# A change to a kernel

A Trainium2 kernel in raw Bass. Each change is traced through the code before it is run; then its result is given, and at the end why.

## The inputs

From the reference program:

~~~python
kernel_name = 'mk_adj_resnorm_d4_adj_r2_1ef789'
~~~

The reference program's inputs, by name, type and shape:

~~~text
x: float32 [4096, 128]
adj: float32 [4096, 4096]
L0_gnn_W1: float32 [128, 128]
L0_gnn_f1: float32 [4096]
L0_gnn_W2: float32 [128, 128]
L0_gnn_f2: float32 [4096]
L1_gnn_weight: float32 [256, 128]
L2_gnn_W_msg: float32 [128, 128]
L2_gnn_b_msg: float32 [128]
L2_gnn_W_q: float32 [128, 128]
L2_gnn_W_k: float32 [128, 128]
L2_gnn_gate_bias: float32 []
L2_gnn_W_upd: float32 [256, 128]
L2_gnn_b_upd: float32 [128]
L2_gnn_ln_gamma: float32 [128]
L2_gnn_ln_beta: float32 [128]
L3_gnn_W: float32 [128, 128]
L3_gnn_b: float32 [128]
~~~

## The kernel

This version passes the check below. Parts that the changes do not touch are left out, as marked.

~~~python
from collections import namedtuple
from contextlib import ExitStack
import concourse.bass as bass
from concourse import mybir
P = 128
N = 4096
F = 128
NB = N // P
CH = 1024
NC = N // CH
CB = CH // P
SJ = 2
STEPS = NB // SJ
LOADS = 5
RING = 4
BANK = 512
HALVES = CH // BANK
HB = CB // HALVES
PASSES = 8
GATED = 6
AHEAD = 4
LONE_LOGITS = 5
A_EXP = 10
G_EXP = 12
Y_EXP = [3, -2, 0, -5, 5, 2, 5, 5]
Q_EXP, K_EXP = -3, 4
LN_EPS = 1e-5
RSQRT_GUESS = 0x5F3759DF
G_RING = 4
NEWTON = 3
ALU = mybir.AluOpType
ACT = mybir.ActivationFunctionType
AX = mybir.AxisListType.X
F32 = mybir.dt.float32
F16 = mybir.dt.float16
UP, DOWN = [0, 1, 2, 3], [3, 2, 1, 0]
ORDER = {0: UP, 1: UP, 2: DOWN, 3: UP, 4: DOWN, 5: UP, 6: UP, 7: UP, 8: DOWN}
WHOLE = (1, 7)
HALF = (2, 3, 4, 5, 8)
AHEAD_OF = (1, 2, 3, 4, 7)
LATE = (4,)
SAVED_IN = {(2, 0): 1, (3, 0): 1, (3, 1): 1, (2, 3): 2, (1, 3): 2, (0, 3): 2, (0, 2): 2, (1, 0): 3, (2, 1): 3,
            (3, 2): 3, (1, 2): 4, (0, 1): 4}
SQUARE_SLOTS = 4
GATED_ORDER = {0: [1, 2, 0, 3], 1: [0, 2, 3, 1], 2: [0, 1, 3, 2], 3: [0, 1, 2, 3]}
PER_CHUNK = {
    "rows": {0: 1, 1: 1, 2: 1, 3: 1, 4: 2, 5: 5, 6: 1, 7: 2, 8: 2},
    "x_T": {4: 1, 5: 1},
    "relu_z": {2: 1},
    "val": {1: 1, 3: 1, 4: 1, 5: 1, 6: 1},
    "nonlin": {6: 1, 7: 1, 8: 1},
    "swished": {7: 1, 8: 1},
    "resid": {6: 1, 8: 1},
    "ln": {4: 1, 5: 1, 6: 2, 8: 1},
    "msg": {5: 1},
    "qk": {5: 2},
}
def nth(stage, p, k, run=0):
    per = PER_CHUNK[stage]
    return NC * sum(n for q, n in per.items() if q < p) + per[p] * k + run + 1
OWN, BOTH, TAIL = "own", "own and next, step by step", "own, then next"
GROUP = STEPS // NC
Block = namedtuple("Block", "p k i j mode")
def blocks_of(p):
    o = ORDER[p]
    both, last = (BOTH, TAIL) if p in AHEAD_OF else (OWN, OWN)
    if p == GATED:
        at = [(k, j, OWN) for k in range(NC) for j in GATED_ORDER[k]]
# ... lines 69 to 95 left out
    first, last = {}, {}
    for n, x in enumerate(key):
        first.setdefault(x, n)
        last[x] = n
    return steps, [Unit(st, use, s, first[x] == n, last[x] == n) for n, ((st, use, s), x) in enumerate(zip(units, key))]
STREAM, UNITS = plan()
FIRST_USE, LAST_USE, SUM_DONE = {}, {}, {}
for _n, _u in enumerate(UNITS):
    FIRST_USE.setdefault(_u.step.n, _n)
    LAST_USE[_u.step.n] = _n
    SUM_DONE[_u.step.p, _u.step.k, _u.use] = _n
PLAIN_BEFORE = [sum(st.p != GATED for st in STREAM[:n]) for n in range(len(STREAM) + 1)]
GATED_FROM = PLAIN_BEFORE.index(PLAIN_BEFORE[-1] - sum(st.p > GATED for st in STREAM))
SQUARED = [st.n for st in STREAM if SAVED_IN.get((st.i, st.j0 * P // CH)) == st.p]
SQUARED_BEFORE = [sum(n < m for n in SQUARED) for m in range(len(STREAM) + 1)]
SAVED = sorted((p, k) for p, k, use in SUM_DONE if use == "next")
LAST_GATED = 10 + GATED
LENGTH = {0: 1, 1: 4, 2: 3, 3: 3, 4: 7, 5: 10, 6: 23, 7: 4, 8: 9, LAST_GATED: 14}
def timing(p, k):
    return LAST_GATED if (p, k) == (GATED, NC - 1) else p
def epilogues():
    out = [(0, k, k) for k in range(NC)]
    for p in range(1, PASSES + 1):
        for k in range(NC):
            q, kk, before = out[-1]
            out.append((p, k, max(SUM_DONE[p, k, "own"] + 1, before + LENGTH[timing(q, kk)])))
    return out[:-1]
EPILOGUES = epilogues()
def epilogue_by_unit():
    at = {}
    for p, k in SAVED:
        at.setdefault(SUM_DONE[p, k, "next"] + 1, []).append((p, k, "save"))
    for p, k, start in EPILOGUES:
        for t in range(LENGTH[timing(p, k)] + 1):
            at.setdefault(start + t, []).append((p, k, t))
    return at
DUE_AT = epilogue_by_unit()
THE_END = max(DUE_AT)
def build(nc, adj, x, xt, W1, f1, W2, f2, Wcat, W_msg, b_msg, W_qT, W_kT, gate_bias, W_upd, b_upd, ln_g,
          ln_b, W3, b3, out):
    with ExitStack() as ctx:
        def sb(name, shape, dt=F32):
            return ctx.enter_context(nc.sbuf_tensor(name, shape, dt))
        def sem(name):
            return ctx.enter_context(nc.semaphore(name))
# ... lines 141 to 145 left out
        x_rows = sb("x_rows", [P, NB, F])
        x_T = sb("x_T", [P, N])
        squares = sb("squares", [P, SQUARE_SLOTS, SJ * CH])
        qT_hi, qT_lo, kT_hi, kT_lo = [squares[:, t, :].bitcast(F16) for t in range(SQUARE_SLOTS)]
        gates = sb("gates", [P, G_RING, CH])
        z_T = sb("z_T", [P, CH])
        val = sb("val", [P, CB, F])
        tmp = sb("tmp", [P, CB, F])
        tmp_T = tmp[:, :, :].rearrange("p b f -> p (b f)")
        xn = sb("xn", [P, CB, F])
        xn_T = xn[:, :, :].rearrange("p b f -> p (b f)")
        bn = sb("bn", [P, CB, 6])
        moments = sb("moments", [P, CB, 2])
        stats = sb("stats", [P, 3, CB])
        ident = sb("ident", [P, P])
        w1, w2, w3 = sb("w1", [P, F]), sb("w2", [P, F]), sb("w3", [P, F])
        wcat, wupd = sb("wcat", [P, 2, F]), sb("wupd", [P, 2, F])
        wmsg, w_qk = sb("wmsg", [P, F]), sb("w_qk", [P, F])
        wqT, wkT = tmp[:, 0, :], tmp[:, 1, :]
        f1c, f2c = sb("f1c", [P, NB]), sb("f2c", [P, NB])
        bmsg, gbias, b3c = sb("bmsg", [P, 1]), sb("gbias", [P, 1]), sb("b3c", [P, 1])
        bupd, gam, bet = sb("bupd", [P, F]), sb("gam", [P, F]), sb("bet", [P, F])
        acc = ctx.enter_context(nc.psum_tensor("acc", [P, 2, CH], F32))
        spare = ctx.enter_context(nc.psum_tensor("spare", [P, CH], F32))
        rows = ctx.enter_context(nc.psum_tensor("rows", [P, CB, F], F32))
        s_small = sem("small_loaded")
        s_w1, s_x = sem("w1_loaded"), sem("x_loaded")
        s_xt = [sem(f"xt_loaded{i}") for i in range(NC)]
        s_a = [sem(f"a_loaded{i}") for i in range(LOADS)]
        s_id0, s_id = sem("ident_zero"), sem("ident_ready")
        s_ahi, s_alo, s_unit = sem("a_hi_ready"), sem("a_lo_ready"), sem("unit_multiplied")
        s_lg, s_pr = sem("logits_ready"), sem("probs_ready")
        s_sq = sem("diagonal_step_squared")
        s_save = sem("squares_to_save")
        s_stored = [sem(f"squares_stored{i}") for i in range(SQUARE_SLOTS)]
        s_g, s_glo = sem("gates_ready"), sem("g_lo_ready")
        s_ghi_act, s_ghi_dve = sem("g_hi_by_scalar"), sem("g_hi_by_vector")
        s_rows, s_xT = sem("rows_written"), sem("x_T_saved")
        s_zt, s_val, s_nl, s_sw = sem("z_T_ready"), sem("val_ready"), sem("nonlinearity_done"), sem("swish_done")
        s_res = sem("residual_added")
        s_bn, s_moments, s_var = sem("ln_bn"), sem("ln_moments"), sem("ln_var")
        s_scaled, s_ln = sem("ln_gain_applied"), sem("ln_done")
        s_guess, s_newton = sem("ln_guess"), sem("ln_newton")
        s_yhi, s_y = sem("y_hi_ready"), sem("y_ready")
        s_saved, s_zrelu = sem("next_sums_saved"), sem("z_T_relu_done")
        s_wqk_product, s_wqk = sem("w_qk_product"), sem("w_qk_ready")
        s_msg, s_qkhi, s_qk = sem("m_T_ready"), sem("qk_hi_ready"), sem("qk_ready")
        s_half, s_out, s_last_out = sem("half_of_last_multiplied"), sem("out_stored"), sem("last_halves_stored")
        saved_squares = nc.dram_tensor("saved_squares", (NC, STEPS, P, SJ, CH), F32, kind="Internal").ap()
        small = [(w2[:], W2), (w3[:], W3), (wmsg[:], W_msg), (wqT, W_qT),
                 (wkT, W_kT), (wcat[:, :, :], Wcat.rearrange("(t k) n -> k t n", t=2)),
                 (wupd[:, :, :], W_upd.rearrange("(t k) n -> k t n", t=2)), (f1c[:], f1), (f2c[:], f2),
                 (bmsg[:], b_msg.rearrange("(k a) -> k a", a=1)), (gbias[:], gate_bias.partition_broadcast(P)),
                 (bupd[:], b_upd.partition_broadcast(P)), (gam[:], ln_g.partition_broadcast(P)),
                 (bet[:], ln_b.partition_broadcast(P)), (b3c[:], b3.rearrange("(k a) -> k a", a=1))]
        SMALL = 16 * len(small)
        def blk(t, b):
            return t[:, b * P:(b + 1) * P]
        def over_blocks(v):
            return v[:, :].unsqueeze(1).to_broadcast([P, CB, F])
        def over_features(v):
            return v.unsqueeze(2).to_broadcast([P, CB, F])
        def normalised(p, k, run=0):
            return xn[:, :, :] if p == GATED and run == 0 else x_chunk(p, k)
        def x_chunk(p, k):
            i = ORDER[p][k]
            return x_rows[:, i * CB:(i + 1) * CB, :]
        def x_T_chunk(p, k):
            i = ORDER[p][k]
            return x_T[:, i * CH:(i + 1) * CH]
        def y_chunk(y, p, k):
            i = ORDER[p][k]
            return y[:, p % 2, i * CH:(i + 1) * CH]
        def flat(v):
            return v.rearrange("p b f -> p (b f)")
        def y_ready(p, j):
            return NC * p + ORDER[p].index(j) + 1
        def epilogue(stages, since, until):
            for n in range(since, until + 1):
                for p, k, t in DUE_AT.get(n, []):
                    for stage in stages.get(timing(p, k), {}).get(t, []):
                        stage(p, k)
            return max(since, until + 1)
        def freed(st):
            return LAST_USE[st.n - RING] + 1 if st.n >= RING else 0
        def loaded(st):
            return a_ring[:, st.n % LOADS, :, :]
        def slot(t, st):
            return t[:, st.n % RING, :, :]
        def half(v, h):
            return v[:, h * HB:(h + 1) * HB, :]
        def half_T(v, h):
            return v[:, h * BANK:(h + 1) * BANK]
        def last(stage, n):
            return nth(stage, PASSES, NC - 1) - 1 + n
        def part(i):
            return gates[:, i, :]
        def gated_index(st, s):
            return (st.n - GATED_FROM) * SJ + s
        def square_slot(st):
            return SQUARED_BEFORE[st.n] % SQUARE_SLOTS
        def diagonal(st):
            return st.i == st.j0 // CB
        def diagonals_before(st):
            return sum(diagonal(t) for t in STREAM[GATED_FROM:st.n])
        def high_by_vector(u):
            return diagonal(STREAM[GATED_FROM + u // SJ]) and u % SJ == 1
        def highs_by_vector(u):
            return sum(high_by_vector(v) for v in range(u))
        def slot_free(u):
            before = STREAM[GATED_FROM + u // SJ - RING]
            return LAST_USE[before.n] + 1 - (SJ - 1 - u % SJ if before.p == GATED else 0)
        def in_idle_sums(u):
            return u % NB >= LONE_LOGITS and (u - LONE_LOGITS) % 2 == 0
        def logits_of(u):
            return acc[:, (u // NB + 1) % 2, :] if in_idle_sums(u) else spare[:, :]
        def logits_before(u):
            v = u - 1
            while v >= 0 and in_idle_sums(v) != in_idle_sums(u):
                v -= 1
            return v if in_idle_sums(u) is False or v // NB == u // NB else -1
        def takes_over(p, k):
            return (p - 1, NC - 1 - k) in SAVED
        def back(p):
            return 2.0 ** -((G_EXP if p == GATED else A_EXP) + Y_EXP[p - 1])
        def buffers_free(eng, p, k):
            if p == PASSES and k:
                eng.wait_ge(s_ln, nth("ln", p, k - 1))
            else:
                eng.wait_ge(s_y, NC * p + k)
            if p in (4, 5) and (p, k) != (4, 0):
                q, kk = (p, k - 1) if k else (p - 1, NC - 1)
                eng.wait_ge(s_xT, nth("x_T", q, kk))
        def y_source(p, k):
            if p in (0, 2, 5, 7):
                return flat(rows[:, :, :])
            return flat(val[:, :, :]) if p in (1, 3) else flat(normalised(p, k, 1))
        block = ctx.enter_context(nc.Block())
        @block.sync
        def _(sp):
            def load(st):
                if st.n >= LOADS:
                    before = STREAM[st.n - LOADS]
                    if before.p == GATED:
                        sp.wait_ge(s_g, gated_index(before, SJ - 1) + 1)
                    else:
                        sp.wait_ge(s_alo, PLAIN_BEFORE[before.n] + 1)
                        if before.n in SQUARED:
                            sp.wait_ge(s_save, SQUARED_BEFORE[before.n] + 1)
                source = adj
                if st.p == GATED and not diagonal(st):
                    source = saved_squares
                    if st.n == GATED_FROM:
                        for t in range(SQUARE_SLOTS):
                            sp.wait_ge(s_stored[t], 16 * len(SQUARED) // SQUARE_SLOTS)
                sp.dma_start(loaded(st), source[st.i, st.j0 // SJ]).then_inc(s_a[st.n % LOADS], 16)
                if st.n >= LOADS and before.n in SQUARED:
                    sp.dma_start(saved_squares[before.i, before.j0 // SJ],
                                 squares[:, square_slot(before), :].rearrange("p (s c) -> p s c", s=SJ)
                                 ).then_inc(s_stored[square_slot(before)], 16)
            for ic in range(NC):
                sp.dma_start(x_T[:, ic * CH:(ic + 1) * CH], xt[:, ic * CH:(ic + 1) * CH]).then_inc(s_xt[ic], 16)
                load(STREAM[ic])
            for st in STREAM[NC:]:
                load(st)
            for h in range(HALVES):
                sp.wait_ge(s_ln, last("ln", h + 1))
                first = ORDER[PASSES][NC - 1] * CB + h * HB
                sp.dma_start(out[:, first:first + HB, :], x_rows[:, first:first + HB, :]).then_inc(s_last_out, 16)
            sp.wait_ge(s_out, 16 * (NC - 1))
            sp.wait_ge(s_last_out, 16 * HALVES)
        @block.tensor
        def _(pe):
            def transposes(source):
                for b in range(CB):
                    last = pe.transpose(rows[:, b, :], source(b), ident[:, :])
                last.then_inc(s_rows, 1)
            def by_node(*terms):
                for b in range(CB):
                    for t, (left, right) in enumerate(terms):
                        last = pe.matmul(rows[:, b, :], blk(left, b), right, start=(t == 0), stop=(t == len(terms) - 1))
                last.then_inc(s_rows, 1)
            def by_feature(weight, right):
                for h in range(HALVES):
                    last = pe.matmul(flat(rows[:, :, :])[:, h * BANK:(h + 1) * BANK], weight,
                                     right[:, h * BANK:(h + 1) * BANK], start=True, stop=True)
                last.then_inc(s_rows, 1)
            def project(p, k):
                if p == 0:
# ... lines 335 to 356 left out
            def swished_rows(p, k):
                pe.wait_ge(s_sw, nth("swished", p, k))
                transposes(lambda b: blk(xn_T, b))
            def x_transposes(p, k):
                pe.wait_ge(s_ln, nth("ln", p, k))
                transposes(lambda b: normalised(p, k)[:, b, :])
            def messages(p, k):
                pe.wait_ge(s_xT, nth("x_T", p, k))
                by_feature(wmsg[:], x_T_chunk(p, k))
            def query_key_weights(p, k):
                if k == 0:
                    pe.wait_ge(s_small, SMALL)
                    pe.matmul(spare[:, :F], wqT, wkT, start=True, stop=True).then_inc(s_wqk_product, 1)
            def queries(p, k):
                pe.wait_ge(s_msg, nth("msg", p, k))
                by_feature(w_qk[:], tmp_T)
            def message_rows(p, k):
                pe.wait_ge(s_qk, nth("qk", p, k, 1))
                transposes(lambda b: blk(tmp_T, b))
# ... lines 376 to 387 left out
            at = 0
            def product(unit, s, halves=range(HALVES)):
                st = unit.step
                y_pass = st.p - 1 if unit.use == "own" else st.p
# ... lines 392 to 401 left out
            def logit(u):
# ... lines 403 to 409 left out
                if j % CB == 0 and st.k == 0:
                    pe.wait_ge(s_qk, nth("qk", 5, ORDER[5].index(j // CB), 1 if u == 0 else 0))
                if u % NB == 0 and st.k:
                    pe.wait_ge(s_qk, nth("qk", 5, ORDER[5].index(st.i), 1))
                for t, (k, q) in enumerate([(kT_hi, qT_hi), (kT_hi, qT_lo), (kT_lo, qT_hi)]):
                    for h in range(HALVES):
# ... lines 416 to 442 left out
            def half_step(t, h):
                unit = UNITS[t - GROUP]
                if h == 0:
                    pe.wait_ge(s_alo, PLAIN_BEFORE[unit.step.n] + 1)
                for s in range(SJ):
                    mm = product(unit, s, [h])
                return mm
            def project_half(h):
                pe.wait_ge(s_zt, NC * PASSES - 1 + h + 1)
                pe.matmul(half_T(flat(rows[:, :, :]), h), w3[:], half_T(z_T, h), start=True,
                          stop=True).then_inc(s_rows, 1)
            def swished_half(h):
                pe.wait_ge(s_sw, last("swished", h + 1))
                for b in range(h * HB, (h + 1) * HB):
                    mm = pe.transpose(rows[:, b, :], blk(xn_T, b), ident[:, :])
                mm.then_inc(s_rows, 1)
# ... lines 459 to 468 left out
        def _(act):
            act.dma_start(w1[:], W1).then_inc(s_w1, 16)
            def evacuate(p, k):
                if not takes_over(p, k):
                    act.wait_ge(s_unit, SUM_DONE[p, k, "own"] + 1)
                    buffers_free(act, p, k)
                    act.activation(z_T[:, :], acc[:, k % 2, :], ACT.Copy, scale=back(p)).then_inc(s_zt, 1)
            def save_sums(p, k):
                i = ORDER[p][k]
                act.wait_ge(s_unit, SUM_DONE[p, k, "next"] + 1)
                act.wait_ge(s_zt, NC * (p - 1) + k + 1)
                act.activation(part(i), spare[:, :], ACT.Copy, scale=back(p + 1)).then_inc(s_saved, 1)
            def relu_z(p, k):
                act.wait_ge(s_zt, NC * (p - 1) + k + 1)
                act.activation(z_T[:, :], z_T[:, :], ACT.Relu).then_inc(s_zrelu, 1)
            def y_high(p, k):
                if p in (0, 2, 5, 7):
                    act.wait_ge(s_rows, nth("rows", p, k, PER_CHUNK["rows"][p] - 1))
                elif p in (1, 3):
                    act.wait_ge(s_val, nth("val", p, k))
                else:
                    act.wait_ge(s_ln, nth("ln", p, k, PER_CHUNK["ln"][p] - 1))
                act.activation(y_chunk(y_hi, p, k), y_source(p, k), ACT.Copy, scale=2.0 ** Y_EXP[p]).then_inc(s_yhi, 1)
            def save_x_T(p, k):
                act.wait_ge(s_rows, nth("rows", p, k, 1))
                act.activation(x_T_chunk(p, k), flat(rows[:, :, :]), ACT.Copy).then_inc(s_xT, 1)
            def save_m_T(p, k):
                act.wait_ge(s_rows, nth("rows", p, k, 2))
                act.activation(tmp_T, flat(rows[:, :, :]), ACT.Identity, bias=bmsg[:, 0:1]).then_inc(s_msg, 1)
            def save_w_qk(p, k):
                if k == 0:
                    act.wait_ge(s_wqk_product, 1)
                    act.activation(w_qk[:], spare[:, :F], ACT.Copy).then_inc(s_wqk, 1)
            def qk_high(run, dst, exp):
                def go(p, k):
                    i = ORDER[p][k]
                    if k == 0 and not run:
                        for t in range(SQUARE_SLOTS):
                            act.wait_ge(s_stored[t], 16 * len(SQUARED) // SQUARE_SLOTS)
                    if run:
                        act.wait_ge(s_rows, nth("rows", p, k, 3))
                    else:
                        act.wait_ge(s_msg, nth("msg", p, k))
                    act.activation(dst[:, i * CH:(i + 1) * CH], flat(rows[:, :, :]) if run else tmp_T, ACT.Copy,
                                   scale=2.0 ** exp).then_inc(s_qkhi, 1)
                return go
            def relu(p, k):
                act.wait_ge(s_val, nth("val", p, k))
                act.activation(val[:, :, :], val[:, :, :], ACT.Relu).then_inc(s_nl, 1)
            def sigmoid(p, k):
                act.wait_ge(s_rows, nth("rows", p, k))
                act.activation(tmp_T, flat(rows[:, :, :]), ACT.Sigmoid, bias=b3c[:, 0:1]).then_inc(s_nl, 1)
            stages = {
                0: {0: [y_high]},
                1: {0: [evacuate], 1: [save_w_qk], 2: [y_high]},
                2: {0: [evacuate, relu_z], 2: [y_high]},
                3: {0: [evacuate], 2: [y_high]},
                4: {0: [evacuate], 5: [y_high], 7: [save_x_T]},
                5: {0: [evacuate], 5: [save_x_T], 6: [save_m_T], 7: [qk_high(0, kT_hi, K_EXP)],
                    8: [qk_high(1, qT_hi, Q_EXP)], 9: [y_high]},
                6: {1: [evacuate], 6: [relu], 23: [y_high]},
                7: {0: [evacuate], 2: [sigmoid], 3: [y_high]},
                8: {0: [evacuate], 2: [sigmoid]},
                LAST_GATED: {0: [evacuate], 3: [relu], 14: [y_high]},
            }
            for p in AHEAD_OF:
                stages[p]["save"] = [save_sums]
            at = 0
            def split_high(st):
                act.wait_ge(s_a[st.n % LOADS], 16 * (st.n // LOADS + 1))
                if st.n >= RING:
                    act.wait_ge(s_unit, freed(st))
                act.activation(slot(a_hi, st), loaded(st), ACT.Copy, scale=2.0 ** A_EXP).then_inc(s_ahi, 1)
                if st.n in SQUARED:
                    n = SQUARED_BEFORE[st.n]
                    if n >= SQUARE_SLOTS:
                        act.wait_ge(s_stored[square_slot(st)], 16 * (n // SQUARE_SLOTS))
                    act.activation(squares[:, square_slot(st), :].rearrange("p (s c) -> p s c", s=SJ), loaded(st),
                                   ACT.Square).then_inc(s_save, 1)
            def gate_high(u):
                if high_by_vector(u):
                    return
                st = STREAM[GATED_FROM + u // SJ]
                act.wait_ge(s_g, u + 1)
                act.wait_ge(s_unit, slot_free(u))
                act.activation(slot(a_hi, st)[:, u % SJ, :], gates[:, u % G_RING, :], ACT.Copy).then_inc(s_ghi_act, 1)
            def square(st):
                act.wait_ge(s_a[st.n % LOADS], 16 * (st.n // LOADS + 1))
                act.activation(loaded(st), loaded(st), ACT.Square).then_inc(s_sq, 1)
            for st in STREAM:
# ... lines 559 to 562 left out
                for s in range(SJ):
# ... lines 564 to 570 left out
                    act.activation(gates[:, u % G_RING, :], logits_of(u), ACT.Sigmoid, bias=gbias[:, 0:1],
                                   scale=2.0 ** -(Q_EXP + K_EXP) * F ** -0.5).then_inc(s_pr, 1)
                    if u >= 1:
                        gate_high(u - 1)
                    if s == SJ - 1 and u < NB * NC - 1 and diagonal(STREAM[st.n + 1]):
                        square(STREAM[st.n + 1])
                    if u == NB * NC - 1:
                        gate_high(u)
            epilogue(stages, at, THE_END)
            for h in range(HALVES):
                act.wait_ge(s_half, h + 1)
                if h == 0:
                    buffers_free(act, PASSES, NC - 1)
                act.activation(half_T(z_T, h), half_T(acc[:, (NC - 1) % 2, :], h), ACT.Copy,
                               scale=back(PASSES)).then_inc(s_zt, 1)
                act.wait_ge(s_rows, last("rows", 1 if h == 0 else 3))
                act.activation(half_T(tmp_T, h), half_T(flat(rows[:, :, :]), h), ACT.Sigmoid,
                               bias=b3c[:, 0:1]).then_inc(s_nl, 1)
        @block.vector
        def _(dve):
            def take_over(p, k):
                if takes_over(p, k):
                    i = ORDER[p][k]
                    dve.wait_ge(s_unit, SUM_DONE[p, k, "own"] + 1)
                    buffers_free(dve, p, k)
                    dve.wait_ge(s_saved, SAVED.index((p - 1, ORDER[p - 1].index(i))) + 1)
                    dve.scalar_tensor_tensor(out=z_T[:, :], in0=acc[:, k % 2, :], scalar=back(p), in1=part(i),
                                             op0=ALU.mult, op1=ALU.add).then_inc(s_zt, 1)
            def y_low(p, k):
                dve.wait_ge(s_yhi, NC * p + k + 1)
                dve.scalar_tensor_tensor(out=y_chunk(y_lo, p, k), in0=y_source(p, k), scalar=2.0 ** Y_EXP[p],
                                         in1=y_chunk(y_hi, p, k), op0=ALU.mult, op1=ALU.subtract).then_inc(s_y, 1)
            def values(p, k):
                i = ORDER[p][k]
                dve.wait_ge(s_rows, nth("rows", p, k))
# ... lines 606 to 609 left out
                if p in (1, 3):
                    right, op = over_features((f1c if p == 1 else f2c)[:, i * CB:(i + 1) * CB]), ALU.mult
                elif p in (4, 5):
                    right, op = x_chunk(p, k), ALU.add
                else:
                    right, op = over_blocks(bupd), ALU.add
                dve.tensor_tensor(val[:, :, :], rows[:, :, :], right, op).then_inc(s_val, 1)
            def swish(p, k):
                dve.wait_ge(s_nl, nth("nonlin", p, k))
                dve.scalar_tensor_tensor(out=xn_T, in0=flat(rows[:, :, :]), scalar=b3c[:, 0:1], in1=tmp_T, op0=ALU.add,
                                         op1=ALU.mult).then_inc(s_sw, 1)
            def residual(p, k):
                if p == GATED:
                    dve.wait_ge(s_ln, nth("ln", p, k, 0))
                else:
                    dve.wait_ge(s_rows, nth("rows", p, k, 1))
                update = xn if p == GATED else rows
                dve.tensor_tensor(val[:, :, :], update[:, :, :], x_chunk(p, k), ALU.add).then_inc(s_res, 1)
            def moments_of(blocks, before):
                for b in blocks:
                    dve.bn_stats(bn[:, b, :], val[:, b, :]).then_inc(s_bn, 1)
                dve.wait_ge(s_bn, before + len(blocks))
                for b in blocks:
                    dve.bn_aggr(moments[:, b, :], bn[:, b, :]).then_inc(s_moments, 1)
            def rstd_of(blocks, moments_done, n):
                var, r, t = [stats[:, v, blocks[0]:blocks[-1] + 1] for v in range(3)]
                as_int = lambda v: v.bitcast(mybir.dt.int32)
                dve.wait_ge(s_moments, moments_done)
                dve.tensor_scalar(var, moments[:, blocks[0]:blocks[-1] + 1, 1], LN_EPS, None,
                                  ALU.add).then_inc(s_var, 1)
                dve.wait_ge(s_var, n)
                dve.tensor_scalar(as_int(r), as_int(var), -0.5, float(RSQRT_GUESS), ALU.mult,
                                  ALU.add).then_inc(s_guess, 1)
                dve.wait_ge(s_guess, n)
                for step in range(NEWTON):
                    done = 3 * (NEWTON * (n - 1) + step)
                    if step:
                        dve.wait_ge(s_newton, done)
                    dve.tensor_tensor(t, r, r, ALU.mult).then_inc(s_newton, 1)
                    dve.wait_ge(s_newton, done + 1)
                    dve.scalar_tensor_tensor(out=t, in0=t, scalar=-0.5, in1=var, op0=ALU.mult,
                                             op1=ALU.mult).then_inc(s_newton, 1)
                    dve.wait_ge(s_newton, done + 2)
                    dve.scalar_tensor_tensor(out=r, in0=t, scalar=1.5, in1=r, op0=ALU.add,
                                             op1=ALU.mult).then_inc(s_newton, 1)
            def ln_moments(run, ready, stage):
                def go(p, k):
                    dve.wait_ge(ready, nth(stage, p, k))
                    moments_of(range(CB), CB * (nth("ln", p, k, run) - 1))
                return go
            def ln_rstd(run):
                def go(p, k):
                    n = nth("ln", p, k, run)
                    rstd_of(range(CB), CB * n, n)
                return go
            def normalise_blocks(blocks, dst, n):
                dve.wait_ge(s_newton, 3 * NEWTON * n)
                for b in blocks:
                    op = dve.tensor_scalar(dst(b), val[:, b, :], moments[:, b, 0:1], stats[:, 1, b:b + 1], ALU.subtract,
                                           ALU.mult)
                op.then_inc(s_ln, 1)
            def normalise(run):
                def go(p, k):
                    normalise_blocks(range(CB), lambda b: normalised(p, k, run)[:, b, :], nth("ln", p, k, run))
                return go
            def normalise_affine(p, k):
                n = nth("ln", p, k, 0)
                dve.wait_ge(s_newton, 3 * NEWTON * n)
                for b in range(CB):
                    dve.scalar_tensor_tensor(out=xn[:, b, :], in0=val[:, b, :], scalar=moments[:, b, 0:1], in1=gam[:, :],
                                             op0=ALU.subtract, op1=ALU.mult).then_inc(s_scaled, 1)
                for b in range(CB):
                    dve.wait_ge(s_scaled, CB * (nth("resid", p, k) - 1) + b + 1)
                    op = dve.scalar_tensor_tensor(out=xn[:, b, :], in0=xn[:, b, :], scalar=stats[:, 1, b:b + 1],
                                                  in1=bet[:, :], op0=ALU.mult, op1=ALU.add)
                op.then_inc(s_ln, 1)
            def qk_low(run, hi, lo, exp):
                def go(p, k):
                    i = ORDER[p][k]
                    dve.wait_ge(s_qkhi, nth("qk", p, k, run))
                    dve.scalar_tensor_tensor(out=lo[:, i * CH:(i + 1) * CH],
                                             in0=flat(rows[:, :, :]) if run else tmp_T, scalar=2.0 ** exp,
                                             in1=hi[:, i * CH:(i + 1) * CH], op0=ALU.mult,
                                             op1=ALU.subtract).then_inc(s_qk, 1)
                return go
            stages = {
                0: {0: [y_low]},
                1: {0: [take_over], 1: [values], 2: [y_low]},
                2: {0: [take_over], 2: [y_low]},
                3: {0: [take_over], 1: [values], 2: [y_low]},
                4: {0: [take_over], 1: [values, ln_moments(0, s_val, "val"), ln_rstd(0), normalise(0)], 5: [y_low]},
                5: {0: [take_over], 1: [values], 2: [ln_moments(0, s_val, "val"), ln_rstd(0), normalise(0)],
                    7: [qk_low(0, kT_hi, kT_lo, K_EXP)], 8: [qk_low(1, qT_hi, qT_lo, Q_EXP)], 9: [y_low]},
                6: {5: [values], 8: [ln_moments(0, s_nl, "nonlin")], 10: [ln_rstd(0)], 12: [normalise_affine],
                    15: [residual], 17: [ln_moments(1, s_res, "resid")], 20: [ln_rstd(1)], 21: [normalise(1)],
                    23: [y_low]},
                7: {2: [swish], 3: [y_low]},
                8: {0: [take_over], 2: [swish], 4: [residual], 5: [ln_moments(0, s_res, "resid")], 6: [ln_rstd(0), normalise(0)]},
                LAST_GATED: {2: [values], 4: [ln_moments(0, s_nl, "nonlin")], 5: [ln_rstd(0)], 6: [normalise_affine],
                    8: [residual], 10: [ln_moments(1, s_res, "resid")], 11: [ln_rstd(1), normalise(1)], 14: [y_low]},
            }
            at = 0
            def split_low(st):
                dve.wait_ge(s_ahi, PLAIN_BEFORE[st.n] + 1)
                dve.scalar_tensor_tensor(out=slot(a_lo, st).rearrange("p s c -> p (s c)"),
                                         in0=loaded(st).rearrange("p s c -> p (s c)"), scalar=2.0 ** A_EXP,
                                         in1=slot(a_hi, st).rearrange("p s c -> p (s c)"), op0=ALU.mult,
                                         op1=ALU.subtract).then_inc(s_alo, 1)
            def gate_high(u):
                if high_by_vector(u):
                    st = STREAM[GATED_FROM + u // SJ]
                    dve.wait_ge(s_g, u + 1)
                    dve.wait_ge(s_unit, slot_free(u))
                    dve.tensor_copy(slot(a_hi, st)[:, u % SJ, :], gates[:, u % G_RING, :]).then_inc(s_ghi_dve, 1)
            def gate_low(u):
                st = STREAM[GATED_FROM + u // SJ]
                if high_by_vector(u):
                    dve.wait_ge(s_ghi_dve, highs_by_vector(u) + 1)
                else:
                    dve.wait_ge(s_ghi_act, u - highs_by_vector(u) + 1)
                dve.tensor_tensor(slot(a_lo, st)[:, u % SJ, :], gates[:, u % G_RING, :], slot(a_hi, st)[:, u % SJ, :],
                                  ALU.subtract).then_inc(s_glo, 1)
            for st in STREAM:
                if st.p != GATED:
# ... lines 734 to 736 left out
                for s in range(SJ):
# ... lines 738 to 744 left out
                    dve.scalar_tensor_tensor(out=gates[:, u % G_RING, :], in0=gates[:, u % G_RING, :],
                                             scalar=2.0 ** G_EXP, in1=loaded(st)[:, s, :], op0=ALU.mult,
                                             op1=ALU.mult).then_inc(s_g, 1)
                    if u >= 1:
                        gate_low(u - 1)
                    gate_high(u)
                    if u == NB * NC - 1:
                        gate_low(u)
            epilogue(stages, at, THE_END)
            def swish_half(h):
                dve.wait_ge(s_nl, last("nonlin", h + 1))
                dve.scalar_tensor_tensor(out=half_T(xn_T, h), in0=half_T(flat(rows[:, :, :]), h), scalar=b3c[:, 0:1],
                                         in1=half_T(tmp_T, h), op0=ALU.add, op1=ALU.mult).then_inc(s_sw, 1)
            def moments_half(h):
                dve.wait_ge(s_rows, last("rows", 2 if h == 0 else 4))
                dve.tensor_tensor(half(val, h), half(rows, h), half(x_chunk(PASSES, NC - 1), h),
                                  ALU.add).then_inc(s_res, 1)
                dve.wait_ge(s_res, last("resid", h + 1))
                moments_of(range(h * HB, (h + 1) * HB), CB * last("ln", 0) + h * HB)
            def rstd_half(h):
                rstd_of(range(h * HB, (h + 1) * HB), CB * last("ln", 0) + (h + 1) * HB, last("ln", h + 1))
            def normalise_half(h):
                first = ORDER[PASSES][NC - 1] * CB
                normalise_blocks(range(h * HB, (h + 1) * HB), lambda b: x_rows[:, first + b, :], last("ln", h + 1))
            swish_half(0)
            moments_half(0)
            swish_half(1)
            rstd_half(0)
            normalise_half(0)
            moments_half(1)
            rstd_half(1)
            normalise_half(1)
        @block.gpsimd
        def _(pool):
            pool.memset(ident[:, :], 0.0).then_inc(s_id0, 1)
            pool.wait_ge(s_id0, 1)
            pool.affine_select(out=ident[:, :], in_=ident[:, :], compare_op=ALU.not_equal, fill=1.0, base=0,
                               pattern=[[-1, P]], channel_multiplier=1).then_inc(s_id, 1)
            def store(p, k):
                i = ORDER[p][k]
                pool.wait_ge(s_ln, nth("ln", p, k))
                pool.dma_start(out[:, i * CB:(i + 1) * CB, :], x_chunk(p, k)).then_inc(s_out, 16)
            stages = {8: {6: [store]}}
            at = 0
            pool.wait_ge(s_alo, RING)
            for dst, src in small:
                pool.dma_start(dst, src).then_inc(s_small, 16)
            pool.wait_ge(s_alo, STEPS * NC)
            pool.dma_start(x_rows[:, :, :], x).then_inc(s_x, 16)
            epilogue(stages, at, THE_END)
def kernel(**inputs):
    import numpy as np
    import concourse.bacc as bacc
    from concourse.bass_utils import run_bass_kernel_spmd
    def columns(v):
        return np.ascontiguousarray(v.reshape(NB, P).T)
    adj = np.asarray(inputs["adj"])
    x = np.asarray(inputs["x"])
    laid_out = {
        "adj": np.ascontiguousarray(adj.reshape(NC, CH, STEPS, SJ, P).transpose(0, 2, 4, 3, 1)),
        "x": np.ascontiguousarray(x.reshape(NB, P, F).transpose(1, 0, 2)),
        "xt": np.ascontiguousarray(x.T),
        "W1": np.asarray(inputs["L0_gnn_W1"]), "f1": columns(np.asarray(inputs["L0_gnn_f1"])),
        "W2": np.asarray(inputs["L0_gnn_W2"]), "f2": columns(np.asarray(inputs["L0_gnn_f2"])),
        "Wcat": np.asarray(inputs["L1_gnn_weight"]),
        "W_msg": np.asarray(inputs["L2_gnn_W_msg"]), "b_msg": np.asarray(inputs["L2_gnn_b_msg"]),
        "W_qT": np.ascontiguousarray(np.asarray(inputs["L2_gnn_W_q"]).T),
        "W_kT": np.ascontiguousarray(np.asarray(inputs["L2_gnn_W_k"]).T),
        "gate_bias": np.asarray(inputs["L2_gnn_gate_bias"]).reshape(1),
        "W_upd": np.asarray(inputs["L2_gnn_W_upd"]), "b_upd": np.asarray(inputs["L2_gnn_b_upd"]),
        "ln_g": np.asarray(inputs["L2_gnn_ln_gamma"]), "ln_b": np.asarray(inputs["L2_gnn_ln_beta"]),
        "W3": np.asarray(inputs["L3_gnn_W"]), "b3": np.asarray(inputs["L3_gnn_b"]),
    }
    nc = bacc.Bacc("TRN2", target_bir_lowering=False, num_devices=1)
    arrays, args = {}, {}
    for name, a in laid_out.items():
        arrays[f"{name}_dram"] = a
        args[name] = nc.dram_tensor(f"{name}_dram", a.shape, mybir.dt.from_np(a.dtype), kind="ExternalInput").ap()
    args["out"] = nc.dram_tensor("out_dram", (P, NB, F), F32, kind="ExternalOutput").ap()
    build(nc, **args)
    r = run_bass_kernel_spmd(nc, [arrays], core_ids=[0])
    return np.ascontiguousarray(r.results[0]["out_dram"].transpose(1, 0, 2)).reshape(N, F)
~~~

## The check

Each version is built for the chip and then run in the instruction-level simulator with its race detector on. The run must end, and the outputs must be finite and agree with the reference within bounds. A version can fail by a data race, a semaphore race, a deadlock, NaN or inf, wrong values, a read of memory that it has not written, or a refusal by the build. The simulator fills memory that was never written with NaN and refuses most reads of bytes that still belong to an earlier tile. The race detector takes semaphore waits and drains, with what follows from them, as order. Queue order serves between TensorE's matmuls and transposes, except in the row-tile case below; on another engine it does not order a compute instruction's write after an earlier compute instruction's read, whatever the distance. It also counts as data races, when nothing orders them, two engines on one PSUM bank and 32-partition quadrant, reads included; two matmuls from different row tiles of one tiling mode into one bank and quadrant; and two Pool instructions in which different Q7 cores both read or both write the same 16 partitions, the cores being counted from each operand's start partition. A wait on an engine's compute instruction covers its earlier compute instructions. Most reads of SBUF or PSUM bytes last written under another tensor's name are refused, padding included.

## Change 1, to the kernel above

~~~diff
--- before.py
+++ after.py
@@ -25,9 +25,7 @@
 Y_EXP = [3, -2, 0, -5, 5, 2, 5, 5]
 Q_EXP, K_EXP = -3, 4
 LN_EPS = 1e-5
-RSQRT_GUESS = 0x5F3759DF
 G_RING = 4
-NEWTON = 3
 ALU = mybir.AluOpType
 ACT = mybir.ActivationFunctionType
 AX = mybir.AxisListType.X
@@ -51,6 +49,7 @@
     "nonlin": {6: 1, 7: 1, 8: 1},
     "swished": {7: 1, 8: 1},
     "resid": {6: 1, 8: 1},
+    "gain": {6: 2},
     "ln": {4: 1, 5: 1, 6: 2, 8: 1},
     "msg": {5: 1},
     "qk": {5: 2},
@@ -110,7 +109,7 @@
 SQUARED_BEFORE = [sum(n < m for n in SQUARED) for m in range(len(STREAM) + 1)]
 SAVED = sorted((p, k) for p, k, use in SUM_DONE if use == "next")
 LAST_GATED = 10 + GATED
-LENGTH = {0: 1, 1: 4, 2: 3, 3: 3, 4: 7, 5: 10, 6: 23, 7: 4, 8: 9, LAST_GATED: 14}
+LENGTH = {0: 1, 1: 4, 2: 3, 3: 3, 4: 8, 5: 10, 6: 23, 7: 4, 8: 9, LAST_GATED: 14}
 def timing(p, k):
     return LAST_GATED if (p, k) == (GATED, NC - 1) else p
 def epilogues():
@@ -157,6 +156,7 @@
         bn = sb("bn", [P, CB, 6])
         moments = sb("moments", [P, CB, 2])
         stats = sb("stats", [P, 3, CB])
+        minus_half = sb("minus_half", [P, CB])
         ident = sb("ident", [P, P])
         w1, w2, w3 = sb("w1", [P, F]), sb("w2", [P, F]), sb("w3", [P, F])
         wcat, wupd = sb("wcat", [P, 2, F]), sb("wupd", [P, 2, F])
@@ -184,8 +184,8 @@
         s_zt, s_val, s_nl, s_sw = sem("z_T_ready"), sem("val_ready"), sem("nonlinearity_done"), sem("swish_done")
         s_res = sem("residual_added")
         s_bn, s_moments, s_var = sem("ln_bn"), sem("ln_moments"), sem("ln_var")
-        s_scaled, s_ln = sem("ln_gain_applied"), sem("ln_done")
-        s_guess, s_newton = sem("ln_guess"), sem("ln_newton")
+        s_gain, s_ln = sem("ln_gain_applied"), sem("ln_done")
+        s_exponent, s_root, s_shift = sem("exponent_set"), sem("ln_inverse_root"), sem("ln_shift")
         s_yhi, s_y = sem("y_hi_ready"), sem("y_ready")
         s_saved, s_zrelu = sem("next_sums_saved"), sem("z_T_relu_done")
         s_wqk_product, s_wqk = sem("w_qk_product"), sem("w_qk_ready")
@@ -512,6 +512,16 @@
                     act.activation(dst[:, i * CH:(i + 1) * CH], flat(rows[:, :, :]) if run else tmp_T, ACT.Copy,
                                    scale=2.0 ** exp).then_inc(s_qkhi, 1)
                 return go
+            def normalise_blocks(blocks, dst, n):
+                act.wait_ge(s_shift, n)
+                for b in blocks:
+                    op = act.activation(dst(b), val[:, b, :], ACT.Identity, bias=stats[:, 2, b:b + 1],
+                                        scale=stats[:, 1, b:b + 1])
+                op.then_inc(s_ln, 1)
+            def normalise(run):
+                def go(p, k):
+                    normalise_blocks(range(CB), lambda b: normalised(p, k, run)[:, b, :], nth("ln", p, k, run))
+                return go
             def relu(p, k):
                 act.wait_ge(s_val, nth("val", p, k))
                 act.activation(val[:, :, :], val[:, :, :], ACT.Relu).then_inc(s_nl, 1)
@@ -523,13 +533,13 @@
                 1: {0: [evacuate], 1: [save_w_qk], 2: [y_high]},
                 2: {0: [evacuate, relu_z], 2: [y_high]},
                 3: {0: [evacuate], 2: [y_high]},
-                4: {0: [evacuate], 5: [y_high], 7: [save_x_T]},
-                5: {0: [evacuate], 5: [save_x_T], 6: [save_m_T], 7: [qk_high(0, kT_hi, K_EXP)],
+                4: {0: [evacuate], 4: [normalise(0)], 5: [y_high], 8: [save_x_T]},
+                5: {0: [evacuate], 4: [normalise(0)], 5: [save_x_T], 6: [save_m_T], 7: [qk_high(0, kT_hi, K_EXP)],
                     8: [qk_high(1, qT_hi, Q_EXP)], 9: [y_high]},
-                6: {1: [evacuate], 6: [relu], 23: [y_high]},
+                6: {1: [evacuate], 6: [relu], 10: [normalise(0)], 18: [normalise(1)], 21: [y_high]},
                 7: {0: [evacuate], 2: [sigmoid], 3: [y_high]},
-                8: {0: [evacuate], 2: [sigmoid]},
-                LAST_GATED: {0: [evacuate], 3: [relu], 14: [y_high]},
+                8: {0: [evacuate], 2: [sigmoid], 7: [normalise(0)]},
+                LAST_GATED: {0: [evacuate], 3: [relu], 6: [normalise(0)], 11: [normalise(1)], 12: [y_high]},
             }
             for p in AHEAD_OF:
                 stages[p]["save"] = [save_sums]
@@ -586,6 +596,9 @@
                 act.wait_ge(s_rows, last("rows", 1 if h == 0 else 3))
                 act.activation(half_T(tmp_T, h), half_T(flat(rows[:, :, :]), h), ACT.Sigmoid,
                                bias=b3c[:, 0:1]).then_inc(s_nl, 1)
+            first = ORDER[PASSES][NC - 1] * CB
+            for h in range(HALVES):
+                normalise_blocks(range(h * HB, (h + 1) * HB), lambda b: x_rows[:, first + b, :], last("ln", h + 1))
         @block.vector
         def _(dve):
             def take_over(p, k):
@@ -620,7 +633,7 @@
                                          op1=ALU.mult).then_inc(s_sw, 1)
             def residual(p, k):
                 if p == GATED:
-                    dve.wait_ge(s_ln, nth("ln", p, k, 0))
+                    dve.wait_ge(s_gain, nth("gain", p, k, 1))
                 else:
                     dve.wait_ge(s_rows, nth("rows", p, k, 1))
                 update = xn if p == GATED else rows
@@ -631,58 +644,25 @@
                 dve.wait_ge(s_bn, before + len(blocks))
                 for b in blocks:
                     dve.bn_aggr(moments[:, b, :], bn[:, b, :]).then_inc(s_moments, 1)
-            def rstd_of(blocks, moments_done, n):
-                var, r, t = [stats[:, v, blocks[0]:blocks[-1] + 1] for v in range(3)]
-                as_int = lambda v: v.bitcast(mybir.dt.int32)
+            def variance_of(blocks, moments_done, n):
                 dve.wait_ge(s_moments, moments_done)
-                dve.tensor_scalar(var, moments[:, blocks[0]:blocks[-1] + 1, 1], LN_EPS, None,
-                                  ALU.add).then_inc(s_var, 1)
-                dve.wait_ge(s_var, n)
-                dve.tensor_scalar(as_int(r), as_int(var), -0.5, float(RSQRT_GUESS), ALU.mult,
-                                  ALU.add).then_inc(s_guess, 1)
-                dve.wait_ge(s_guess, n)
-                for step in range(NEWTON):
-                    done = 3 * (NEWTON * (n - 1) + step)
-                    if step:
-                        dve.wait_ge(s_newton, done)
-                    dve.tensor_tensor(t, r, r, ALU.mult).then_inc(s_newton, 1)
-                    dve.wait_ge(s_newton, done + 1)
-                    dve.scalar_tensor_tensor(out=t, in0=t, scalar=-0.5, in1=var, op0=ALU.mult,
-                                             op1=ALU.mult).then_inc(s_newton, 1)
-                    dve.wait_ge(s_newton, done + 2)
-                    dve.scalar_tensor_tensor(out=r, in0=t, scalar=1.5, in1=r, op0=ALU.add,
-                                             op1=ALU.mult).then_inc(s_newton, 1)
+                dve.tensor_scalar(stats[:, 0, blocks[0]:blocks[-1] + 1], moments[:, blocks[0]:blocks[-1] + 1, 1], LN_EPS,
+                                  None, ALU.add).then_inc(s_var, 1)
             def ln_moments(run, ready, stage):
                 def go(p, k):
                     dve.wait_ge(ready, nth(stage, p, k))
                     moments_of(range(CB), CB * (nth("ln", p, k, run) - 1))
                 return go
-            def ln_rstd(run):
+            def ln_variance(run):
                 def go(p, k):
                     n = nth("ln", p, k, run)
-                    rstd_of(range(CB), CB * n, n)
+                    variance_of(range(CB), CB * n, n)
                 return go
-            def normalise_blocks(blocks, dst, n):
-                dve.wait_ge(s_newton, 3 * NEWTON * n)
-                for b in blocks:
-                    op = dve.tensor_scalar(dst(b), val[:, b, :], moments[:, b, 0:1], stats[:, 1, b:b + 1], ALU.subtract,
-                                           ALU.mult)
-                op.then_inc(s_ln, 1)
-            def normalise(run):
-                def go(p, k):
-                    normalise_blocks(range(CB), lambda b: normalised(p, k, run)[:, b, :], nth("ln", p, k, run))
-                return go
-            def normalise_affine(p, k):
-                n = nth("ln", p, k, 0)
-                dve.wait_ge(s_newton, 3 * NEWTON * n)
-                for b in range(CB):
-                    dve.scalar_tensor_tensor(out=xn[:, b, :], in0=val[:, b, :], scalar=moments[:, b, 0:1], in1=gam[:, :],
-                                             op0=ALU.subtract, op1=ALU.mult).then_inc(s_scaled, 1)
-                for b in range(CB):
-                    dve.wait_ge(s_scaled, CB * (nth("resid", p, k) - 1) + b + 1)
-                    op = dve.scalar_tensor_tensor(out=xn[:, b, :], in0=xn[:, b, :], scalar=stats[:, 1, b:b + 1],
-                                                  in1=bet[:, :], op0=ALU.mult, op1=ALU.add)
-                op.then_inc(s_ln, 1)
+            def gain_and_shift(p, k):
+                dve.wait_ge(s_ln, nth("ln", p, k, 0))
+                dve.tensor_tensor(xn[:, :, :], xn[:, :, :], over_blocks(gam), ALU.mult).then_inc(s_gain, 1)
+                dve.wait_ge(s_gain, nth("gain", p, k, 0))
+                dve.tensor_tensor(xn[:, :, :], xn[:, :, :], over_blocks(bet), ALU.add).then_inc(s_gain, 1)
             def qk_low(run, hi, lo, exp):
                 def go(p, k):
                     i = ORDER[p][k]
@@ -697,16 +677,16 @@
                 1: {0: [take_over], 1: [values], 2: [y_low]},
                 2: {0: [take_over], 2: [y_low]},
                 3: {0: [take_over], 1: [values], 2: [y_low]},
-                4: {0: [take_over], 1: [values, ln_moments(0, s_val, "val"), ln_rstd(0), normalise(0)], 5: [y_low]},
-                5: {0: [take_over], 1: [values], 2: [ln_moments(0, s_val, "val"), ln_rstd(0), normalise(0)],
+                4: {0: [take_over], 1: [values], 2: [ln_moments(0, s_val, "val"), ln_variance(0)], 6: [y_low]},
+                5: {0: [take_over], 1: [values], 2: [ln_moments(0, s_val, "val"), ln_variance(0)],
                     7: [qk_low(0, kT_hi, kT_lo, K_EXP)], 8: [qk_low(1, qT_hi, qT_lo, Q_EXP)], 9: [y_low]},
-                6: {5: [values], 8: [ln_moments(0, s_nl, "nonlin")], 10: [ln_rstd(0)], 12: [normalise_affine],
-                    15: [residual], 17: [ln_moments(1, s_res, "resid")], 20: [ln_rstd(1)], 21: [normalise(1)],
-                    23: [y_low]},
+                6: {5: [values], 8: [ln_moments(0, s_nl, "nonlin"), ln_variance(0)], 12: [gain_and_shift],
+                    14: [residual], 16: [ln_moments(1, s_res, "resid"), ln_variance(1)], 22: [y_low]},
                 7: {2: [swish], 3: [y_low]},
-                8: {0: [take_over], 2: [swish], 4: [residual], 5: [ln_moments(0, s_res, "resid")], 6: [ln_rstd(0), normalise(0)]},
-                LAST_GATED: {2: [values], 4: [ln_moments(0, s_nl, "nonlin")], 5: [ln_rstd(0)], 6: [normalise_affine],
-                    8: [residual], 10: [ln_moments(1, s_res, "resid")], 11: [ln_rstd(1), normalise(1)], 14: [y_low]},
+                8: {0: [take_over], 2: [swish], 4: [residual],
+                    5: [ln_moments(0, s_res, "resid"), ln_variance(0)]},
+                LAST_GATED: {2: [values], 4: [ln_moments(0, s_nl, "nonlin"), ln_variance(0)], 7: [gain_and_shift],
+                    8: [residual], 9: [ln_moments(1, s_res, "resid"), ln_variance(1)], 13: [y_low]},
             }
             at = 0
             def split_low(st):
@@ -761,30 +741,45 @@
                                   ALU.add).then_inc(s_res, 1)
                 dve.wait_ge(s_res, last("resid", h + 1))
                 moments_of(range(h * HB, (h + 1) * HB), CB * last("ln", 0) + h * HB)
-            def rstd_half(h):
-                rstd_of(range(h * HB, (h + 1) * HB), CB * last("ln", 0) + (h + 1) * HB, last("ln", h + 1))
-            def normalise_half(h):
-                first = ORDER[PASSES][NC - 1] * CB
-                normalise_blocks(range(h * HB, (h + 1) * HB), lambda b: x_rows[:, first + b, :], last("ln", h + 1))
+            def variance_half(h):
+                variance_of(range(h * HB, (h + 1) * HB), CB * last("ln", 0) + (h + 1) * HB, last("ln", h + 1))
             swish_half(0)
             moments_half(0)
             swish_half(1)
-            rstd_half(0)
-            normalise_half(0)
+            variance_half(0)
             moments_half(1)
-            rstd_half(1)
-            normalise_half(1)
+            variance_half(1)
         @block.gpsimd
         def _(pool):
             pool.memset(ident[:, :], 0.0).then_inc(s_id0, 1)
             pool.wait_ge(s_id0, 1)
             pool.affine_select(out=ident[:, :], in_=ident[:, :], compare_op=ALU.not_equal, fill=1.0, base=0,
                                pattern=[[-1, P]], channel_multiplier=1).then_inc(s_id, 1)
+            pool.memset(minus_half[:, :], -0.5).then_inc(s_exponent, 1)
+            def inverse_root_of(blocks, n):
+                if n == 1:
+                    pool.wait_ge(s_exponent, 1)
+                pool.wait_ge(s_var, n)
+                pool.tensor_tensor(stats[:, 1, blocks], stats[:, 0, blocks], minus_half[:, blocks],
+                                   ALU.pow).then_inc(s_root, 1)
+                pool.wait_ge(s_root, n)
+                pool.scalar_tensor_tensor(out=stats[:, 2, blocks], in0=moments[:, blocks, 0], scalar=-1.0,
+                                          in1=stats[:, 1, blocks], op0=ALU.mult, op1=ALU.mult).then_inc(s_shift, 1)
+            def inverse_root(run):
+                def go(p, k):
+                    inverse_root_of(slice(0, CB), nth("ln", p, k, run))
+                return go
             def store(p, k):
                 i = ORDER[p][k]
                 pool.wait_ge(s_ln, nth("ln", p, k))
                 pool.dma_start(out[:, i * CB:(i + 1) * CB, :], x_chunk(p, k)).then_inc(s_out, 16)
-            stages = {8: {6: [store]}}
+            stages = {
+                4: {2: [inverse_root(0)]},
+                5: {2: [inverse_root(0)]},
+                6: {8: [inverse_root(0)], 16: [inverse_root(1)]},
+                8: {5: [inverse_root(0)], 7: [store]},
+                LAST_GATED: {4: [inverse_root(0)], 9: [inverse_root(1)]},
+            }
             at = 0
             pool.wait_ge(s_alo, RING)
             for dst, src in small:
@@ -792,6 +787,8 @@
             pool.wait_ge(s_alo, STEPS * NC)
             pool.dma_start(x_rows[:, :, :], x).then_inc(s_x, 16)
             epilogue(stages, at, THE_END)
+            for h in range(HALVES):
+                inverse_root_of(slice(h * HB, (h + 1) * HB), last("ln", h + 1))
 def kernel(**inputs):
     import numpy as np
     import concourse.bacc as bacc
~~~

### Trace

1. The diff in order.
   - `RSQRT_GUESS` and `NEWTON` go. `PER_CHUNK` gains `"gain": {6: 2}`, and `LENGTH[4]` goes from 7 to 8.
   - New tensor `minus_half` [P, CB]. Semaphores `s_scaled`, `s_guess`, `s_newton` go; `s_gain`, `s_exponent`, `s_root`, `s_shift` come.
   - ACT gains `normalise_blocks`/`normalise`, which read `val` and `stats` rows 1 and 2, write `xn` or `x_rows`, and increment `s_ln`. Its stage tables change, and both last halves are added.
   - DVE keeps the moments and a variance add into `stats` row 0. The gain and shift become two `tensor_tensor` on `xn`, and the stage tables change.
   - Pool gains the memset, pow, `scalar_tensor_tensor`, new stages and two tail calls. `store` moves from 6 to 7.

2. Space, per partition.
   - `a_ring`, `a_hi`, `a_lo`, `y_hi`, `y_lo` are declared in left-out lines. Their uses suggest 40 + 32 + 32 KiB.
   - Printed: `x_rows` 16, `x_T` 16, `squares` 32, `gates` 16, and four 4 KiB buffers. Together that is 200 KiB = 204800.
   - Small ones: 192 + 64 + 96 + 512 + 1536 + 2048 + 1024 + 256 + 12 + 1536 = 7276. The sum is 212076.
   - Adding 32 gives 212108, against about 208 KiB. Padding of the three [P,1] columns to 32 bytes would add 84. It fits.
   - Semaphores grow by one net.

3. Are the counts right?
   - `nth("ln",4,0)` = 1, so the `if n == 1` wait on `s_exponent` falls on the first call, and all later Pool work follows it.
   - Pass 6 chunk 0 gives ln 9 and 10; chunk 3 gives 15 and 16. Pass 8 chunk 3 gives 4*(1+1+2)+3+1 = 20.
   - `last("ln",0)` = 19, so moments before the tail number 152. The halves wait for 156 and 160, and `s_bn` likewise. `s_var`, `s_root`, `s_shift` and `s_ln` each reach 21 with one increment per call.
   - `gain`: chunk 0 waits 1 and residual waits 2; chunk 3 waits 7 and 8. Each of these semaphores has one incrementing engine, so no wait can be met by another engine's increment.

4. Who writes the operands first?
   - DVE writes row 0, then `s_var`. Pool pow writes row 1, then `pool.wait_ge(s_root, n)` before the next instruction reads it. The shift writes row 2, then `s_shift`.
   - ACT waits `s_shift`, which covers the earlier pow. `moments` reaches Pool through `s_var`, since DVE waited `s_moments` before the add.
   - The slice `stats[:, 1, 0:8]` matches `minus_half[:, 0:8]`. All are fp32 in SBUF and start at partition 0, so each Q7 core stays on its own 16 partitions.

5. Are the instructions legal and right in value?
   - ACT computes func(scale*in + bias) with per-partition operands: val*r - mean*r, equal to (val - mean)*r. The inputs to pow are variance + 1e-5, positive, so no NaN arises.
   - The Trainium skill does not say whether Pool takes `ALU.pow` or `scalar_tensor_tensor`. No operand is in PSUM. This remains an open refusal risk.

6. Can DVE or Pool overwrite statistics of call n while others read them?
   - Pass 4, chunk 0 to 1: variance 2 follows `values(4,1)`, which waits `s_rows`. PE's projection is left out but needs z_T, which comes after `buffers_free`, a wait on `s_y` 17.
   - That is `y_low(4,0)`, which waits `s_yhi`, and ACT's `y_high` waits `s_ln` 1. ACT's increment of `s_ln` 1 follows `s_shift` 1, so pow 1, shift 1 and the ACT reads are all finished.
   - Pass 6, run 0 to 1: `dve.wait_ge(s_ln, nth("ln", p, k, 0))` in `gain_and_shift` orders the same facts. Run 1 to the next chunk goes by `s_y`.
   - Pass 8: `buffers_free` waits `s_ln` of chunk k-1. This also closes DVE's own write of `moments` after its variance read, for which queue order would not serve.

7. Is `val` overwritten while ACT reads it?
   - In pass 6 `residual` writes `val` after `s_gain`, itself after `s_ln` run 0. Across chunks the chain of step 6 holds.
   - ACT's own relu of `val` is ordered before its normalise through `s_nl`, `s_var` and `s_shift`.
   - Before the tail, ACT runs `buffers_free(act, PASSES, NC - 1)`, waiting for `s_ln` 19, before it feeds z_T. DVE's `moments_half(0)` comes after the resulting `s_rows`.

8. `xn` and `x_rows`.
   - In pass 6 ACT writes `xn`, DVE multiplies after `s_ln`, adds after `s_gain`, and residual waits for the add. The next ACT write of `xn` is after the next `s_shift`, beyond residual's read.
   - ACT overwrites `x_chunk` in passes 4 and 5 after `values` read it, covered by `s_var`. `y_high` waits `s_ln` even on the same engine. `x_transposes` waits `s_ln`, which still implies DVE's read of `rows` is over.
   - The x load precedes through DVE; its `s_x` wait is presumably in the left-out part of `values`. Pass 5 rewrites `x_rows` only after `s_xT` and `s_y` of pass 4.

9. Does any stage wait on a later stage?
   - Pass 4: DVE 1, 2; Pool 2; ACT 4, y_high 5; y_low 6; save_x_T 8.
   - Pass 5: DVE 2, Pool 2, ACT 4, save_x_T 5.
   - Pass 6: values 5, relu 6, DVE 8, Pool 8, ACT 10, gain 12, residual 14, moments 16, Pool 16, ACT 18, y_high 21, y_low 22.
   - Last gated: 2, 3, 4, 4, 6, 7, 8, 9, 9, 11, 12, 13, within 14.
   - Pass 8: swish 2, residual 4, moments 5, Pool 5, ACT 7, store 7, within 9.
   - With `LENGTH[4]` = 8, the entry for t=8 is appended before the next chunk's t=0, so save_x_T precedes the evacuate that waits for it.
   - PE's table is left out. Its pass 4 and 5 transposes formerly waited for DVE at 1 and 2 and now wait for ACT at 4. If PE holds one earlier than 4, ACT must get there on ring slack. The printed lines do not settle that.

10. The tail.
    - ACT does both sigmoids before either normalise. Sigmoid 1 waits `s_rows` 3, which needs no `s_ln` of half 0. DVE issues swish 0, moments 0, swish 1, variance 0, moments 1, variance 1, none waiting on ACT's normalise.
    - Pool serves the two halves in that order. Columns 0:4 and 4:8 are disjoint in `stats`, `moments`, `bn` and `val`, so half 1 may run beside ACT's half 0. SP waits `s_ln` 20 and 21, each covering its half.

11. Weighing. No fault follows from the printed lines. Left over are the unseen PE stage numbers and the legality of pow on Pool. The riskiest new access is Pool's rewrite of `stats` rows 1 and 2 across calls, closed by `act.wait_ge(s_shift, n)` before `s_ln` and by `buffers_free`. The forecast is a pass.

Verdict before the run: it passes the check (chance of passing: 83 in 100).

### Result

The version was refused by the build.

~~~text
ValueError: I-13466: Engine Pool is invalid for TensorScalarPtr instruction. Must be DVE. A scalar_tensor_tensor runs only on the Vector engine (DVE), and the compiler refuses the program. Use nc.vector.scalar_tensor_tensor
  line 789, in _: epilogue(stages, at, THE_END)
  line 227, in epilogue: stage(p, k)
  line 770, in go: inverse_root_of(slice(0, CB), nth("ln", p, k, run))
  line 766, in inverse_root_of: pool.scalar_tensor_tensor(out=stats[:, 2, blocks], in0=moments[:, blocks, 0], scalar=-1.0,
~~~

## Trying a fix

Step 5 left this refusal open. Its `scalar_tensor_tensor` is the Pool call at line 766, refused as TensorScalarPtr, which must be on DVE. The negation has to move: DVE can write minus the mean into `stats` row 2 before `s_var`, leaving Pool one `tensor_tensor` product and needing no new semaphore.

~~~diff
--- before.py
+++ after.py
@@ -647,4 +647,6 @@
             def variance_of(blocks, moments_done, n):
                 dve.wait_ge(s_moments, moments_done)
+                dve.tensor_scalar(stats[:, 2, blocks[0]:blocks[-1] + 1], moments[:, blocks[0]:blocks[-1] + 1, 0], -1.0,
+                                  None, ALU.mult)
                 dve.tensor_scalar(stats[:, 0, blocks[0]:blocks[-1] + 1], moments[:, blocks[0]:blocks[-1] + 1, 1], LN_EPS,
                                   None, ALU.add).then_inc(s_var, 1)
@@ -764,6 +766,6 @@
                                    ALU.pow).then_inc(s_root, 1)
                 pool.wait_ge(s_root, n)
-                pool.scalar_tensor_tensor(out=stats[:, 2, blocks], in0=moments[:, blocks, 0], scalar=-1.0,
-                                          in1=stats[:, 1, blocks], op0=ALU.mult, op1=ALU.mult).then_inc(s_shift, 1)
+                pool.tensor_tensor(stats[:, 2, blocks], stats[:, 2, blocks], stats[:, 1, blocks],
+                                   ALU.mult).then_inc(s_shift, 1)
             def inverse_root(run):
                 def go(p, k):
~~~

Pool keeps only `tensor_tensor` calls in `inverse_root_of`, and `s_var` also covers the earlier negation on DVE. The counts and the space total stay. The new risk is DVE writing row 2 while ACT still reads it; the chains through `s_ln` that protect `val` close that, and the tail halves use disjoint columns. The first refusal may hide one of `ALU.pow` on Pool, or a wait in the unprinted PE stages. A pass is likely. Chance of passing: 76 in 100.

The patched version passed the check.

The run confirms that Pool takes both `tensor_tensor` forms, `ALU.pow` included, and that row 2 stays ordered with the negation on DVE under `s_var`; the patched version was not run on a chip. The patch cures the fault for the check. It gives up a little of the move to Pool, one small DVE instruction per variance call. A product with a constant -1 tile on Pool would be another place, untried.

## Why change 1 failed

The deciding rule comes from the message: a `scalar_tensor_tensor` is accepted on the Vector engine alone. Shapes, dtype and waits play no part, and the power before it was already accepted by the builder. Before the change, every printed `scalar_tensor_tensor` was issued by `dve`, and the Pool block held no arithmetic of this form.

On a chip. The build refuses this version, so no program exists and nothing reaches a chip.

The trace in hindsight. Step 5 named the right instruction but left its refusal as an open risk without weighing it. Step 11 then shrank the doubt to "the legality of pow on Pool", so the real fault vanished from the final weighing, and 83 was too high. Step 11 also named a rewrite of `stats` as the riskiest new access, while the fault lay in the instruction form. The absence of PSUM operands, noted in step 5, settled nothing here, since an engine can also be refused by instruction.

The printed code gave a hint rather than proof: all printed `scalar_tensor_tensor` calls of the original kernel sit in the vector block, and its Pool block has only `memset`, `affine_select`, DMAs and waits. Every Pool arithmetic instruction was therefore new and needed its own engine check. Whoever knows the rule sees the fault in that one line.

Recounted, the layer-norm counts 9, 10, 15, 16 and 20 and the 152 moments agree with the code. The byte sum 212108 adds up too, but its 104 KiB for `a_ring`, `a_hi`, `a_lo`, `y_hi` and `y_lo` is inferred from their uses, since their declarations are left out. The refused version never ran. The patched version did, with the same stages and waits, and passed, so the stage order that step 9 left open holds there, and no race was found on the paths of steps 6 to 10.

To carry over. When a change moves arithmetic from the Vector engine to Pool, check each instruction form against the engines that accept it, `scalar_tensor_tensor` in particular, besides checking where its operands live. An engine question left open in a step must be carried by name into the final weighing.
